# A change to a kernel

A Trainium2 kernel in raw Bass. Each change is traced through the code before it is run; then its result is given, and at the end why.

## The inputs

From the reference program:

~~~python
kernel_name = 'mk_vit_tower_d2_tok_img256_r4_cf2a62'
~~~

The reference program's inputs, by name, type and shape:

~~~text
x: float32 [4, 64, 64, 64]
L0_tok_qkv_w: float32 [192, 64]
L0_tok_qkv_b: float32 [192]
L0_tok_proj_w: float32 [64, 64]
L0_tok_proj_b: float32 [64]
L0_attn_W_qkv: float32 [192, 64]
L0_attn_W_proj: float32 [64, 64]
L0_attn_b_proj: float32 [64]
L0_attn_temperature: float32 [1]
L0_ffn_route_id: int32 [64]
L0_ffn_Wi: float32 [128, 64]
L0_ffn_bi: float32 [128]
L0_ffn_Wr: float32 [2, 16, 128, 128]
L0_ffn_br: float32 [2, 16, 128]
L0_ffn_Ws: float32 [2, 1, 128, 128]
L0_ffn_bs: float32 [2, 1, 128]
L0_ffn_Wo: float32 [64, 128]
L0_ffn_bo: float32 [64]
L1_attn_Wqkv: float32 [64, 192]
L1_attn_bqkv: float32 [192]
L1_ffn_weight: float32 [1, 8, 64, 64]
L1_ffn_proj_w: float32 [8, 64]
L1_ffn_proj_b: float32 [8]
L1_ffn_scale: float32 [1, 1, 64]
~~~

## The kernel

This version passes the check below. Parts that the changes do not touch are left out, as marked.

~~~python
from contextlib import ExitStack
import numpy as np
import concourse.bass as bass
from concourse import mybir
F32 = mybir.dt.float32
BF16 = mybir.dt.bfloat16
I32 = mybir.dt.int32
ALU = mybir.AluOpType
ACT = mybir.ActivationFunctionType
AX = mybir.AxisListType
P = 128
B, H, W, C = 4, 64, 64, 64
NH, HD = 8, 8
TOK = B * H * W
TILES = TOK // P
WIN = 8
QP = 4
NQ = QP * QP
HALF = 3
KS = QP + 2 * HALF
NKL = KS * KS
NKT = WIN * WIN
NC = W // QP
GUARD = 16
EDGES = GUARD + HALF * W
FLAT = B * H * W + 2 * EDGES
LEAD = 5
EDGE = (C - 1, 0)
HOT = (0, 1)
BIG = 1.0e9
TINY = 2.0 ** -126
HID, NEXP, NLAY = 128, 16, 2
NG = 8
EPS = 1e-5
ALPHA = 0.99
STRIPS = H // QP
def head_rows():
    r = np.arange(P)
    return r // 32, r % 32 // HD, r % HD
def key_order():
    order = []
    for first, n in ((3, QP), (7, 3), (0, 3)):
        order += [r * KS + first + k for r in range(KS) for k in range(n)]
    return order
def shape_tables():
# ... lines 46 to 50 left out
    _, use, d = head_rows()
# ... lines 52 to 80 left out
    t["edge"] = np.tile(edge.reshape(STRIPS, 2, 8, NKL)[:, :, :, order].reshape(STRIPS, 2, 8 * NKL), (B, 1, 1))
# ... lines 82 to 91 left out
    t["decay_q"] = np.tile((ALPHA ** (i + 1) / np.sqrt(C))[None, :], (P, 2)).astype(np.float32)
# ... lines 93 to 104 left out
def build(nc, a, out):
    ctx = ExitStack()
    with ctx:
        def sb(name, shape, dt=F32):
            return ctx.enter_context(nc.sbuf_tensor(name, shape, dt))
        def sem(name):
            return ctx.enter_context(nc.semaphore(name))
        bank = {n: ctx.enter_context(nc.psum_tensor("ps_" + n, [P, 512], F32)) for n in ("T", "J1", "AV", "OT")}
        double = [ctx.enter_context(nc.psum_tensor("ps_D%d" % n, [P, 1024], F32)) for n in range(2)]
# ... lines 114 to 169 left out
        PARTS = 96
# ... lines 171 to 173 left out
        k_d = nc.dram_tensor("k_d", (C, FLAT), F32, kind="Internal").ap()
        v_d = nc.dram_tensor("v_d", (FLAT, C), F32, kind="Internal").ap()
        q_d = nc.dram_tensor("q_d", (NSTRIP, P, P), F32, kind="Internal").ap()
# ... lines 177 to 190 left out
        def named(prefix, *names):
            return {n: sem(prefix + "_" + n) for n in names}
        def times(count, most=None):
            if isinstance(count, int):
                return max(min(count, most) if most else count, 0) + 1
            return count + 1
        s_settled = sem("settled")
        def settle(eng):
            eng.sem_inc(s_settled, 1)
        T1 = named("tok", "x_in", "xT_ps", "xT_sb", "qk_ps", "rope_mul", "rope", "k_ps", "k_sb", "v_ps", "v_sb", "max_ps", "max_done", "top_ps", "top_sb",
                   "scores", "exp_done", "av_done", "rec_done", "attn_out", "proj", "h_done")
        T2 = named("loc", "q_in", "k_in", "edge_in0", "edge_in1", "v_in0", "v_in1", "q_block", "k_patch", "max_ps", "max_done", "maxT", "negmax",
                   "scores", "exp_done", "av_done", "rec_done", "attn_out", "proj", "h_done")
        L = named("pre", "stats", "mv", "veps", "rstd", "xn", "xT_ps", "xT_sb", "kq_ps", "v_ps", "k_sb", "q_sb", "v_sb", "stored0", "stored1",
                  "padded", "biased")
        FF = named("ffn", "stats", "mv", "veps", "rstd", "xn", "xT_ps", "xT_sb", "w_in", "hid_ps", "hid_sb", "biased", "out_ps", "h_done")
        RT = named("ret", "stats", "mv", "veps", "rstd", "xn", "xT_ps", "xT_sb", "uv_ps", "ud", "v", "kd", "s_ps", "sd", "state", "out_ps", "h_done")
        BN = named("bin", "stats", "mv", "veps", "rstd", "xn", "xs", "g_ps", "gates", "x_ps", "xg", "x_in", "w_ps", "sign", "clip",
                   "y_part", "ysum", "y_ps", "ys", "y", "stored")
        CREDIT = 4
        def credited(count):
            return count + 1 + CREDIT
# ... lines 213 to 215 left out
        def top_half(ap):
            return ap.bitcast(BF16).rearrange("p (n e) -> p n e", e=2)[:, :, 1]
        s_loc, m_loc = [bank["S0"], bank["S1"]], [bank["J2"], bank["MX"]]
        def rows_of(x):
            return slice(C * x, C * (x + 1))
        def window(ab, p):
            w = 4 * ab + p
            return slice(w * NKT, (w + 1) * NKT)
        def inside(i):
            return i if not isinstance(i, int) or 0 <= i < NSTRIP else None
        def staggered(eng, strips):
            for j in range(8):
                strips(j, j % 2)
            with eng.Fori(8, NSTRIP - 2, 2) as j:
                strips(j, 0)
                strips(j + 1, 1)
            for j in range(NSTRIP - 2, NSTRIP + 7):
                strips(j, j % 2)
        def ring(n, par):
            return double[(n + par) % 2]
        def unit(k, par):
            return ring(k - 1 if k < 6 else k, par)
        def strips_ahead(eng, front, strip):
            front()
            strip(0, 0)
            strip(0, 1)
            full = (NSTRIP - LEAD - 1) // 2
            with eng.Fori(1, full) as j:
                strip(j, 0)
                strip(j, 1)
            for j in range(full, NSTRIP // 2):
                strip(j, 0)
                strip(j, 1)
        def ahead(j, par):
            i = j * 2 + par
            m = i + LEAD
            return m if not isinstance(i, int) or m < NSTRIP else None
        def made(j, par):
            i = j * 2 + par
            return min(i + LEAD + 1, NSTRIP) if isinstance(i, int) else i + LEAD + 1
        def pairs(eng, part, end=1):
            part(0, 0)
            part(0, 1)
            with eng.Fori(1, NT // 2 - end) as j:
                part(j, 0)
                part(j, 1)
            for j in range(NT // 2 - end, NT // 2):
                part(j, 0)
                part(j, 1)
        def after(j, par):
            return (j, 1) if par == 0 else (j + 1, 0)
        def before(j, par):
            return (j, 0) if par == 1 else (j - 1, 1)
        NT = TOK // 512
        NS = TOK // 256
        def value_rows(i, group):
            first, n = ((0, QP), (1, 3), (NC - 1, 3))[group]
            src = v_d[bass.ds(i * (QP * W) + GUARD + first, NC), :]
            return bass.AP(src.tensor, src.offset, [[W * C, KS], [NC * C, n], [1, NC * C]])
        def value_keys(par, group):
            at, n = ((0, QP), (QP * KS, 3), (7 * KS, 3))[group]
            return v_patch[at:at + KS * n, par, :, :].rearrange("k a c -> k (a c)")
        block = ctx.enter_context(nc.Block())
        @block.sync
        def _(sp):
# ... lines 281 to 293 left out
            def x_in(i):
                sp.wait_ge(T1["xT_ps"], times(i))
                sp.dma_start(xin[:, :, :], x_v[:, bass.ds(i * 4, 4), :]).then_inc(T1["x_in"], 16)
# ... lines 297 to 323 left out
            def stored(pair, par):
                sp.wait_ge(L["stored%d" % par], times((pair + 1) * 48))
            def keys_in(i):
                sp.wait_ge(T2["k_patch"], times(i * 2))
                settle(sp)
                for x in range(2):
                    sp.dma_start(key_st[rows_of(x), :], k_d[:, bass.ds(i * (QP * W) + GUARD - 8 + 8 * x, KS * W + 8)]).then_inc(T2["k_in"], 16)
                sp.wait_ge(T2["q_block"], times(i))
                settle(sp)
                sp.dma_start(q_st[:, :], q_d[bass.ds(i, 1), :, :].rearrange("a r n -> (a r) n")).then_inc(T2["q_in"], 16)
            def edge_in(i, par):
                sp.wait_ge(T2["scores"], credited((i - 1) * 2))
                settle(sp)
                sp.dma_start(key_rows[EDGE[0]:C + EDGE[1] + 1, par, :], a["edge"][bass.ds(i, 1), :, :].rearrange("a x n -> (a x) n")).then_inc(T2["edge_in%d" % par], 16)
            def front():
                store_rows(0, 0)
                store_rows(1, 1)
                sp.wait_ge(L["padded"], times(16 * 4))
                stored(0, 0)
                stored(0, 1)
                keys_in(0)
                store_rows(2, 0)
            def strip(j, par):
                i = j * 2 + par
                flat = isinstance(i, int)
                edge_in(i, par)
                if not flat or i + 2 < NS:
                    stored(j + 1, par)
                if not flat or i + 1 < NS:
                    keys_in(i + 1)
                if not flat or i + 3 < NS:
                    store_rows(i + 3, 1 - par)
# ... lines 356 to 358 left out
            def weights_in(i):
                sp.wait_ge(FF["hid_sb"], times(i * 3))
                settle(sp)
                e = sp.value_load(route_x[0:1, bass.ds(i, 1)], min_val=0, max_val=NEXP)
                sp.dma_start(w_exp[:, :, :], experts[:, :, bass.ds(e, 1), :].rearrange("p l a n -> p l (a n)")).then_inc(FF["w_in"], 16)
            def store(i):
                sp.wait_ge(BN["y"], times(i + 1))
                settle(sp)
                sp.dma_start(o_v[:, bass.ds(i * 2, 2), :], yo[:, :, :]).then_inc(BN["stored"], 16)
            def spread_in(g, par):
                sp.wait_ge(BN["xg"], times(g + 1))
                sp.wait_ge(BN["w_ps"], times((g - 1) * 8))
                for part in range(3):
                    for n in range(4):
                        sp.dma_start(x_parts[par][32 * part:32 * (part + 1), 1024 * n:1024 * (n + 1)], xg[32 * n:32 * (n + 1), :]).then_inc(BN["x_in"], 16)
            def strips(j, par):
                if not isinstance(j, int) or j < NS:
                    weights_in(j)
                p, g = inside(j - 7), inside(j - 4)
                if p is not None:
                    store(p)
                if g is not None:
                    spread_in(g, par)
# ... lines 382 to 386 left out
        def _(gp):
# ... lines 388 to 411 left out
            def patches(buf):
                v = buf[:, :]
                near = bass.AP(v.tensor, v.offset + 8, [list(v.ap[0]), [1, 8], [NC, QP * KS]])
                far = bass.AP(v.tensor, v.offset + 9, [list(v.ap[0]), [1, 8], [NC - 2, 2], [W, KS], [NC, 3]])
                return near, far
            def inv_std(name, q, i):
                _, _, veps, rstd = ln_sb[name]
                gp.wait_ge(q["veps"], times(i + 1))
                gp.tensor_tensor(rstd[:, :], veps[:, :], minus_half[:, 0:veps.shape[1]], ALU.pow).then_inc(q["rstd"], 1)
            def norm_and_bias(m):
                inv_std("pre", L, m)
                bias_rows(m)
            def bias_rows(m):
                gp.wait_ge(L["xn"], times((m + 1) * 2))
                settle(gp)
                gp.tensor_tensor(h[:, bass.ds(m * 2, 2), :], h[:, bass.ds(m * 2, 2), :],
                                 bias2[:, :].rearrange("p (a c) -> p a c", a=1).broadcast_to((P, 2, C)), ALU.add).then_inc(L["biased"], 1)
            def strip_patches(i, par):
                gp.wait_ge(T2["q_in"], times((i + 1) * 16))
                gp.wait_ge(T2["scores"], credited((i - 1) * 2))
                settle(gp)
                gp.tensor_tensor(q_block[:, par, :].rearrange("c (p h q) -> c p h q", h=NH, q=NQ),
# ... lines 434 to 442 left out
            def front():
                for m in range(LEAD + 1):
                    norm_and_bias(m)
                gp.wait_ge(T1["scores"], times(NT * 2))
                strip_patches(0, 0)
                strip_patches(1, 1)
            def strip(j, par):
                i = j * 2 + par
                m = made(j, par)
                nxt = not isinstance(i, int) or i + 2 < NS
                if not isinstance(m, int) or m < NS:
                    inv_std("pre", L, m)
                if nxt:
                    strip_patches(i + 2, par)
                if not isinstance(m, int) or m < NS:
                    bias_rows(m)
# ... lines 459 to 478 left out
        def _(pe):
            def turn(src, width, n, q, k):
                settle(pe)
                for t in range(n):
                    mm = pe.transpose(bank["T"][0:width, t * P:(t + 1) * P], src(t), ident[:, :])
                mm.then_inc(q[k], 1)
            pe.sem_inc(T2["scores"], CREDIT)
            pe.sem_inc(T2["av_done"], CREDIT)
            for stage in (FF, RT, BN):
# ... lines 488 to 493 left out
            def tok_turn(i):
                pe.wait_ge(T1["x_in"], times((i + 1) * 16))
                pe.wait_ge(T1["rope_mul"], times((i - 1) * 2 + 1))
                pe.wait_ge(T1["v_sb"], times(i * 4))
                turn(lambda t: xin[:, t, :], C, 4, T1, "xT_ps")
            def tok_qk(i):
                pe.wait_ge(T1["xT_sb"], times(i + 1))
                pe.wait_ge(T1["rope_mul"], times(i * 2))
                pe.wait_ge(T1["k_sb"], times(i * 2))
                settle(pe)
                pe.matmul(bank["T"][:, :], w_qk[:, :], xT[:, :], start=True, stop=True)
                pe.matmul(bank["J1"][:, :], w_qk_swap[:, :], xT[:, :], start=True, stop=True).then_inc(T1["qk_ps"], 1)
            def tok_keys(i, par):
                pe.wait_ge(T1["rope"], times(i + 1))
                settle(pe)
                pe.matmul(bank["J1"][:, :], key_shift[:, :], rot[:, par, :], start=True, stop=True).then_inc(T1["k_ps"], 1)
            def tok_v(i):
                pe.wait_ge(T1["rope_mul"], times(i * 2 + 1))
                settle(pe)
                for p in range(4):
                    for ab in range(2):
                        mm = pe.matmul(bank["T"][C * ab:C * (ab + 1), p * C:(p + 1) * C], xT[0:C, window(ab, p)], w_v1[0:C, :], start=True, stop=True)
                mm.then_inc(T1["v_ps"], 1)
# ... lines 517 to 530 left out
            def tok_top(i):
                pe.wait_ge(T1["max_done"], times((i + 1) * 4))
                settle(pe)
                pe.transpose(s_tok[3][:, 0:P], top1[:, :, :].rearrange("q j n -> q (j n)"), ident[:, :]).then_inc(T1["top_ps"], 1)
            def tok_scores(i, par):
                pe.wait_ge(T1["top_sb"], times(i + 1))
                settle(pe)
                for g in range(2):
                    for p in range(4):
                        for e in range(2):
# ... lines 541 to 546 left out
                            for j in (2 * g, 2 * g + 1):
                                r = slice(32 * j, 32 * (j + 1))
                                for ab in range(2):
                                    m = slice(C * ab, C * (ab + 1))
                                    mm = pe.matmul(s_tok[j][m, at], k_tok[par][r, e, window(ab, p)], rot[r, par, window(ab, p)], start=False, stop=True)
                    mm.then_inc(T1["scores"], 1)
            def tok_values(i, par):
                pe.wait_ge(T1["exp_done"], times(i * 4 + 4))
# ... lines 555 to 568 left out
            def tok_project(i):
                pe.wait_ge(T1["attn_out"], times(i + 1))
                pe.wait_ge(T1["h_done"], times(i))
                settle(pe)
                for y in range(4):
                    for y2 in range(2):
                        for ab in range(2):
                            at = 32 * (2 * y2 + ab)
                            mm = pe.matmul(bank["OT"][at:at + 32, y * C:(y + 1) * C], aT1[:, 32 * (2 * y + y2):32 * (2 * y + y2 + 1)],
                                           w_p1_rows[:, ab, :], start=True, stop=True)
                mm.then_inc(T1["proj"], 1)
# ... lines 580 to 607 left out
            def pre_turn(m):
                pe.wait_ge(L["xn"], times((m + 1) * 2))
                pe.wait_ge(L["xT_sb"], times(m))
                settle(pe)
                for t in range(2):
                    mm = pe.transpose(bank["T"][0:C, 256 + t * P:256 + (t + 1) * P], xn[:, t, :], ident[:, :])
                mm.then_inc(L["xT_ps"], 1)
            def pre_values(m, par):
                pe.wait_ge(L["xT_sb"], times(m + 1))
                pe.wait_ge(L["v_sb"], times(m))
                settle(pe)
                for t in range(2):
                    mm = pe.matmul(bank["OT"][:, 256 + t * C:256 + (t + 1) * C], xnp[:, par, :].rearrange("c (n t) -> c t n", t=2)[:, t, :], w_v2[:, :], start=True, stop=True)
                mm.then_inc(L["v_ps"], 1)
            def pre_keys(m, par, added):
                pe.wait_ge(L["k_sb"], times(m))
                pe.wait_ge(L["q_sb"], times(m))
                pe.wait_ge(T2["h_done"], times(added))
                settle(pe)
                pe.matmul(bank["J1"][:, 256:512], w_kq2[:, :], xnp[:, par, :], start=True, stop=True).then_inc(L["kq_ps"], 1)
            def peak(j, par, g):
                i = j * 2 + par
                if g == 0:
                    pe.wait_ge(T2["q_block"], times(i + 1))
                    pe.wait_ge(T2["k_patch"], times((i + 1) * 2))
                    pe.wait_ge(T2["edge_in%d" % par], times((j + 1) * 16))
                pe.wait_ge(T2["max_done"], times(i * 4 + 2 * g))
                settle(pe)
                n = 4 * NKL
                for x in range(2):
                    pe.matmul(m_loc[x][:, 0:n], top_half(q_rows[rows_of(x), :]), top_half(key_rows[rows_of(x), par, g * n:(g + 1) * n]), start=True, stop=False)
                for u in range(4):
                    for x in range(2):
                        at = 4 * g + u
                        mm = pe.matmul(m_loc[x][:, u * NKL:(u + 1) * NKL], top_half(q_block[rows_of(x), par, at * P:(at + 1) * P]),
                                       top_half(key_patch[rows_of(x), par, at * NKL:(at + 1) * NKL]), start=False, stop=u == 3)
                mm.then_inc(T2["max_ps"], 1)
            def turn_maxima(i, turned):
                pe.wait_ge(L["xT_sb"], times(turned))
                pe.wait_ge(T2["max_done"], times((i + 1) * 4))
                pe.wait_ge(T2["negmax"], times(i))
                pe.transpose(bank["T"][:, 0:P], m_sb[:, :], ident[:, :]).then_inc(T2["maxT"], 1)
            def scores(j, par, g):
                i = j * 2 + par
                if g == 0:
                    pe.wait_ge(T2["negmax"], times(i + 1))
                pe.wait_ge(T2["exp_done"], times(i * 4 + 2 * g))
                settle(pe)
                for u in range(4):
                    for x in range(2):
                        at = 4 * g + u
                        pe.matmul(s_loc[x][0:NKL, u * P:(u + 1) * P], top_half(key_rows[rows_of(x), par, at * NKL:(at + 1) * NKL]), mT[rows_of(x), par, :],
                                  start=True, stop=False)
                    for x in range(2):
                        at = 4 * g + u
                        mm = pe.matmul(s_loc[x][0:NKL, u * P:(u + 1) * P], key_patch[rows_of(x), par, at * NKL:(at + 1) * NKL],
                                       q_block[rows_of(x), par, at * P:(at + 1) * P], start=False, stop=True)
                mm.then_inc(T2["scores"], 1)
            def values(j, par, g):
                i = j * 2 + par
                if g == 0:
                    pe.wait_ge(T2["v_in%d" % par], times((j + 1) * 48))
                    pe.wait_ge(T2["attn_out"], times(i))
                    pe.wait_ge(L["v_sb"], times(made(j, par)))
                pe.wait_ge(T2["exp_done"], times(i * 4 + 2 * g + 2))
                settle(pe)
                sums = bank["OT"][:, 0:P].rearrange("m (r p c) -> m p r c", r=QP, c=QP)
                attn = bank["AV"][:, :].rearrange("m (a r p c) -> m p a r c", a=4, r=QP, c=QP)
                for hd in range(4):
                    for x in range(2):
                        for e in range(2):
                            m = slice(32 * (2 * x + e), 32 * (2 * x + e + 1))
                            at = prob1[0:NKL, 2 * g + x, :].rearrange("k (p h r c) -> k h p r c", p=4, h=NH, r=QP)[:, 4 * e + hd, :, :, :]
                            pe.matmul(sums[m, 4 * g:4 * g + 4, :, :], ones_h[0:NKL, hd, :], at, start=hd == 0, stop=hd == 3)
                for u in range(4):
                    for x in range(2):
                        for e in range(2):
                            m = slice(32 * (2 * x + e), 32 * (2 * x + e + 1))
                            at = prob1[0:NKL, 2 * g + x, u * P + C * e:u * P + C * (e + 1)].rearrange("k (a r c) -> k a r c", a=4, r=QP)
                            mm = pe.matmul(attn[m, 4 * g + u, :, :, :], v_patch[:, par, 8 * x + 4 * g + u, 32 * e:32 * (e + 1)], at, start=True, stop=True)
                mm.then_inc(T2["av_done"], 1)
            def project(i, taken):
                pe.wait_ge(L["k_sb"], times(taken))
                pe.wait_ge(L["q_sb"], times(taken))
                pe.wait_ge(T2["attn_out"], times(i + 1))
                pe.wait_ge(T2["h_done"], times(i))
                settle(pe)
                for t in range(2):
                    for a4 in range(4):
                        for r in (2 * t, 2 * t + 1):
                            for x in range(2):
                                at = C * (r % 2) + 32 * x
                                mm = pe.matmul(bank["J1"][at:at + 32, t * C:(t + 1) * C], aT1[rows_of(x), a4 * P + 32 * r:a4 * P + 32 * (r + 1)],
                                               w_p2[rows_of(x), a4, :], start=a4 == 0, stop=a4 == 3)
                mm.then_inc(T2["proj"], 1)
            def front():
                for m in range(LEAD):
                    pre_turn(m)
                    pre_values(m, m % 2)
                    pre_keys(m, m % 2, 0)
                peak(0, 0, 0)
                peak(0, 0, 1)
                turn_maxima(0, LEAD)
            def strip(j, par):
                i = j * 2 + par
                m = ahead(j, par)
                first, last = isinstance(i, int) and i == 0, isinstance(i, int) and i == NS - 1
                scores(j, par, 0)
                if not last:
                    peak(*after(j, par), 0)
                if m is not None:
                    pre_turn(m)
                if not first:
                    project(i - 1, min(i + LEAD, NS) if isinstance(i, int) else i + LEAD)
                if m is not None:
                    pre_values(m, 1 - par)
                scores(j, par, 1)
                if not last:
                    peak(*after(j, par), 1)
                values(j, par, 0)
                if m is not None:
                    pre_keys(m, 1 - par, i)
                if not last:
                    turn_maxima(i + 1, made(j, par))
                values(j, par, 1)
            strips_ahead(pe, front, strip)
            project(NS - 1, NS)
            pe.matmul(bank["AV"][:, C:C + P], w_qT[:, :], w_kT[:, :], start=True, stop=True).then_inc(s_qk, 1)
            def strips(j, par):
                f, r, g, n, q, p = (inside(j - k) for k in (1, 2, 4, 5, 6, 7))
                turns = min(max(j, 0), NSTRIP + 3) if isinstance(j, int) else j
                def weights(k, half, d):
                    settle(pe)
                    for oh in range(2):
                        for a in range(2):
                            at = (2 * (k % 2) + a) * 4 + k // 2
                            mm = pe.matmul(d[:, a * 512 + oh * 256:a * 512 + (oh + 1) * 256], w_parts[:, at, oh, :, :].rearrange("r i o -> r (i o)"),
                                           x_parts[half][:, at * 256:(at + 1) * 256], start=True, stop=True)
                    mm.then_inc(BN["w_ps"], 1)
                def signed(q, k):
                    if k == 1:
                        pe.wait_ge(BN["clip"], times(q + 1))
                    else:
                        pe.wait_ge(BN["sign"], times(q * 7 + (k if k else 1)))
                def reduce(q, pair):
                    if pair == 0:
                        signed(q, 0)
                    signed(q, 2 * pair + 1)
                    settle(pe)
                    for k in (2 * pair, 2 * pair + 1):
                        for cg in range(4):
                            mm = pe.matmul(bank["AV"][32 * cg:32 * (cg + 1), 0:256], lane_sum[:, int(k == 1), :], sgn[:, k % 4, cg * 256:(cg + 1) * 256],
                                           start=k == 0, stop=k == 7)
                    mm.then_inc(BN["y_part"], 1)
                if q is not None:
                    if isinstance(q, int) and q == 0:
                        pe.wait_ge(BN["xg"], times(2))
                    else:
                        signed(q - 1, 7)
                    weights(1, par, unit(1, par))
                if p is not None:
                    reduce(p, 3)
                if f is not None or g is not None:
                    if f is not None:
                        pe.wait_ge(FF["xn"], times((f + 1) * 2))
                    if g is not None:
                        pe.wait_ge(BN["xn"], times((g + 1) * 2))
                        pe.wait_ge(BN["gates"], times(g))
                    if p is not None:
                        pe.wait_ge(BN["ys"], times(p))
                    pe.wait_ge(FF["xT_sb"], times(j - 1))
                    settle(pe)
                    for t in range(2):
                        mm = pe.transpose(bank["T"][:, t * P:(t + 1) * P], xn_fg[:, t, :], ident[:, :])
                    mm.then_inc(FF["xT_ps"], 1)
                if q is not None:
                    signed(q, 0)
                    weights(2, par, unit(2, par))
                if q is not None:
                    signed(q, 1)
                    weights(3, par, unit(3, par))
                if f is not None or g is not None:
                    pe.wait_ge(FF["xT_sb"], times(turns))
                    if f is not None:
                        pe.wait_ge(FF["h_done"], times(f))
                    if g is not None:
                        pe.wait_ge(BN["xs"], times(g + 1))
                    settle(pe)
                    if f is not None:
                        pe.matmul(bank["J1"][:, 0:256], w_i[0:C, :], xfgT[0:C, :], start=True, stop=True).then_inc(FF["hid_ps"], 1)
                    if g is not None:
                        pe.matmul(bank["T"][:, 0:256], w_gate[C:P, :], xfgT[C:P, :], start=True, stop=True).then_inc(BN["g_ps"], 1)
                if q is not None:
                    pe.wait_ge(BN["ysum"], times(q))
                    reduce(q, 0)
                if r is not None:
                    pe.wait_ge(RT["xn"], times((r + 1) * 2))
                    pe.wait_ge(RT["h_done"], times(r))
                    settle(pe)
                    for t in range(2):
                        mm = pe.transpose(bank["OT"][:, t * P:(t + 1) * P], xn_r[:, t, :], ident[:, :])
                    mm.then_inc(RT["xT_ps"], 1)
# ... lines 810 to 897 left out
        def _(act):
# ... lines 899 to 901 left out
            def tok_turned(i):
                act.wait_ge(T1["xT_ps"], times(i + 1))
                act.activation(xT[0:C, :].rearrange("c (n r w) -> c n r w", n=8, r=WIN),
                               bank["T"][0:C, :].rearrange("c (r n w) -> c n r w", n=8, r=WIN), ACT.Copy).then_inc(T1["xT_sb"], 1)
            def tok_keys(i, par):
                act.wait_ge(T1["k_ps"], times(i + 1))
                for e in range(2):
                    act.activation(k_tok[par][:, e, :], bank["J1"][:, :], ACT.Copy, scale=head_row[:, e:e + 1]).then_inc(T1["k_sb"], 1)
            def tok_v(i, par):
                act.wait_ge(T1["v_ps"], times(i + 1))
                act.wait_ge(T1["av_done"], times(i - 1))
                for ab in range(2):
                    for e in range(2):
                        m = slice(C * ab, C * (ab + 1))
                        at = HD * (2 * e + ab)
                        act.activation(v_tok[par][m, :, 4 * e:4 * e + 4, at:at + HD],
                                       bank["T"][m, 0:256].rearrange("k (p h d) -> k p h d", p=4, d=HD)[:, :, 4 * e:4 * e + 4, :], ACT.Copy).then_inc(T1["v_sb"], 1)
            def tok(j, par):
                i = j * 2 + par
                last = isinstance(i, int)
                act.wait_ge(T1["top_ps"], times(i + 1))
                act.activation(top1_T[:, :], s_tok[3][:, 0:P], ACT.Copy, scale=-1.0).then_inc(T1["top_sb"], 1)
                act.wait_ge(T1["av_done"], times(i))
                for n in range(4):
                    act.wait_ge(T1["scores"], times(i * 2 + n // 2 + 1))
                    act.activation(prob1[:, n, :], s_tok[n][:, :], ACT.Exp).then_inc(T1["exp_done"], 1)
                if not last or i + 1 < NT:
                    tok_keys(i + 1, 1 - par)
                    tok_v(i + 1, 1 - par)
                if not last or i + 2 < NT:
                    tok_turned(i + 2)
            tok_turned(0)
            tok_keys(0, 0)
            tok_v(0, 0)
            tok_turned(1)
            pairs(act, tok)
            act.wait_ge(s_later, 16 * NLATER)
            act.wait_ge(s_const, NCONST)
            def pre_turned(m, par):
                act.wait_ge(L["xT_ps"], times(m + 1))
                act.wait_ge(L["kq_ps"], times(m - 1))
                act.activation(xnp[0:C, par, :].rearrange("c (r b q) -> c r b q", r=QP, b=QP),
                               bank["T"][0:C, 256:512].rearrange("c (r q b) -> c r b q", r=QP, b=QP), ACT.Copy).then_inc(L["xT_sb"], 1)
            def pre_values(m, pair, par):
                act.wait_ge(L["v_ps"], times(m + 1))
                act.wait_ge(L["stored%d" % par], times(pair * 48))
                act.activation(v_sb[:, par, :, :], bank["OT"][:, 256:384].rearrange("p (t c) -> p t c", t=2), ACT.Copy).then_inc(L["v_sb"], 1)
            def pre_keys(m, pair, par):
                act.wait_ge(L["kq_ps"], times(m + 1))
                act.wait_ge(L["stored%d" % par], times(pair * 48))
                act.activation(kpad[:, par, :], bank["J1"][0:C, 256:512], ACT.Copy).then_inc(L["k_sb"], 1)
            def neg_max(i, par):
                act.wait_ge(T2["maxT"], times(i + 1))
                act.activation(mT[:, par, :], bank["T"][:, 0:P], ACT.Copy, scale=-1.0).then_inc(T2["negmax"], 1)
            def front():
                for m in range(LEAD):
                    pre_turned(m, m % 2)
                    pre_values(m, m // 2, m % 2)
                    pre_keys(m, m // 2, m % 2)
                neg_max(0, 0)
                act.wait_ge(T1["av_done"], times(NT))
                act.wait_ge(L["padded"], times(16 * 4))
                for par in range(2):
                    act.wait_ge(L["stored%d" % par], times(48))
                for group in range(3):
                    values_in(0, 0, group)
            def values_in(i, par, group):
                act.wait_ge(T2["av_done"], credited((i - 1) * 2))
                settle(act)
                act.dma_start(value_keys(par, group), value_rows(i, group)).then_inc(T2["v_in%d" % par], 16)
            def strip(j, par):
                i = j * 2 + par
                m = ahead(j, par)
                more = not isinstance(i, int) or i + 1 < NS
                def weights(g):
                    act.wait_ge(T2["scores"], credited(i * 2 + g + 1))
                    act.wait_ge(T2["av_done"], credited((i - 1) * 2 + g + 1))
                    for x in range(2):
                        act.activation(prob1[0:NKL, 2 * g + x, :], s_loc[x][0:NKL, :], ACT.Exp).then_inc(T2["exp_done"], 1)
                weights(0)
                if m is not None:
                    pre_turned(m, 1 - par)
                if not isinstance(i, int) or i + 2 < NS:
                    act.wait_ge(L["stored%d" % par], times((j + 2) * 48))
                if more:
                    values_in(i + 1, 1 - par, 0)
                if m is not None:
                    pre_values(m, j + 2 + par, 1 - par)
                if more:
                    values_in(i + 1, 1 - par, 1)
                weights(1)
                if m is not None:
                    pre_keys(m, j + 2 + par, 1 - par)
                if more:
                    neg_max(i + 1, 1 - par)
                    values_in(i + 1, 1 - par, 2)
            strips_ahead(act, front, strip)
            def strips(j, par):
                f, r, g, q, p = (inside(j - k) for k in (1, 2, 4, 6, 7))
                def sign(k):
                    act.wait_ge(BN["w_ps"], times(q * 8 + k + 1))
                    act.wait_ge(BN["y_part"], times(q * 4 + k // 2 - 1))
                    act.activation(sgn[:, k % 4, :], unit(k, par)[:, :], ACT.Sign).then_inc(BN["sign"], 1)
                if q is not None:
                    sign(0)
                if p is not None:
                    act.wait_ge(BN["y_part"], times(p * 4 + 4))
                    act.wait_ge(BN["y_ps"], times(p))
                    act.activation(ysum[:, :], bank["AV"][:, 0:256], ACT.Copy).then_inc(BN["ysum"], 1)
                if f is not None or g is not None:
                    act.wait_ge(FF["xT_ps"], times(j))
                    act.activation(xfgT[:, :], bank["T"][:, 0:256], ACT.Copy).then_inc(FF["xT_sb"], 1)
                if g is not None:
                    act.wait_ge(BN["x_ps"], times(g))
                    act.activation(xs[:, :], bank["T"][:, 0:256], ACT.Sign).then_inc(BN["xs"], 1)
                if q is not None:
                    sign(2)
                if f is not None:
                    act.wait_ge(FF["hid_ps"], times(f * 3 + 1))
                    act.activation(hidT[:, 0, :], bank["J1"][:, 0:256], ACT.Relu, bias=b_i[:, 0:1]).then_inc(FF["hid_sb"], 1)
                if r is not None:
                    act.wait_ge(RT["xT_ps"], times(r + 1))
                    act.activation(xrT[:, :], bank["OT"][:, 0:256], ACT.Copy).then_inc(RT["xT_sb"], 1)
                if q is not None:
                    sign(3)
                if f is not None:
                    act.wait_ge(FF["hid_ps"], times(f * 3 + 2))
                    act.activation(hidT[:, 1, :], bank["J1"][:, 0:256], ACT.Relu, bias=w_exp[:, 0, HID:HID + 1]).then_inc(FF["hid_sb"], 1)
                if q is not None:
                    sign(4)
                if r is not None:
                    act.wait_ge(RT["ud"], times(r + 1))
                    act.activation(v3[:, :, :], bank["OT"][:, 256:384].rearrange("p (t c) -> p t c", t=2), ACT.Copy).then_inc(RT["v"], 1)
                if q is not None:
                    sign(5)
                if f is not None:
                    act.wait_ge(FF["hid_ps"], times(f * 3 + 3))
                    act.activation(hidT[:, 2, :], bank["J1"][:, 0:256], ACT.Relu, bias=w_exp[:, 1, HID:HID + 1]).then_inc(FF["hid_sb"], 1)
                if q is not None:
                    for k in range(6, 8):
                        sign(k)
            staggered(act, strips)
        @block.vector
        def _(dve):
            def moments(name, q, i, src):
                stats, mv, veps, _ = ln_sb[name]
                n = stats.shape[1]
                for t in range(n):
                    dve.bn_stats(stats[:, t, :], src(t)).then_inc(q["stats"], 1)
                for t in range(n):
                    dve.wait_ge(q["stats"], times(i * n + t + 1))
                    settle(dve)
                    dve.bn_aggr(mv[:, t, :], stats[:, t, :]).then_inc(q["mv"], 1)
                dve.wait_ge(q["mv"], times((i + 1) * n))
                dve.tensor_scalar(veps[:, :], mv[:, :, 1], EPS, None, ALU.add).then_inc(q["veps"], 1)
            def normalize(name, q, i, src, dst, turned, count):
                _, mv, _, rstd = ln_sb[name]
                dve.wait_ge(q["rstd"], times(i + 1))
                dve.wait_ge(turned, times(count))
                for t in range(mv.shape[1]):
                    s = src(t)
                    d = dst(t)
                    if len(d.shape) == 3:
                        s = s.rearrange("p (a c) -> p a c", a=1).broadcast_to((P, 2, C))
                    dve.tensor_scalar(d, s, mv[:, t, 0:1], rstd[:, t:t + 1], ALU.subtract, ALU.mult).then_inc(q["xn"], 1)
            def rows(t0, n):
                return h[:, bass.ds(t0, n), :]
            def row(t0):
                return lambda t: h[:, bass.ds(t0 + t, 1), :].rearrange("p a c -> p (a c)")
            dve.wait_ge(s_w, 16 * NFIRST)
            dve.wait_ge(s_const, NFIRST_CONST)
            dve.wait_ge(s_bias, 1)
            dve.tensor_copy(bias1[:, :], bank["AV"][:, 0:C]).then_inc(s_bias, 1)
            dve.wait_ge(s_bias, 2)
            def routes():
                dve.wait_ge(s_later, 16 * NLATER)
                dve.wait_ge(s_const, NCONST)
                dve.tensor_copy(route_f[:, :], route_i[:, :]).then_inc(s_parts, 1)
                dve.tensor_scalar(route_ok[:, :], route_i[:, :], 0.0, None, ALU.is_ge).then_inc(s_route, 1)
                dve.wait_ge(s_route, 1)
                dve.scalar_tensor_tensor(out=route_ok[:, :], in0=route_i[:, :], scalar=float(NEXP), in1=route_ok[:, :], op0=ALU.is_lt, op1=ALU.mult).then_inc(s_route, 1)
                dve.wait_ge(s_route, 2)
                dve.scalar_tensor_tensor(out=route_f[:, :], in0=route_i[:, :], scalar=-float(NEXP), in1=route_ok[:, :], op0=ALU.add, op1=ALU.mult).then_inc(s_parts, 1)
                dve.wait_ge(s_parts, 2)
                dve.tensor_scalar(route_x[:, :], route_f[:, :], float(NEXP), None, ALU.add).then_inc(s_route, 1)
            def tok_rope(i, par):
                dve.wait_ge(T1["qk_ps"], times(i + 1))
                dve.wait_ge(T1["rope"], times(i))
                dve.tensor_tensor(t_cos[:, :], bank["T"][:, :], cos[:, :], ALU.mult).then_inc(T1["rope_mul"], 1)
                dve.tensor_tensor(t_sin[:, :], bank["J1"][:, :], sin[:, :], ALU.mult).then_inc(T1["rope_mul"], 1)
                dve.wait_ge(T1["rope_mul"], times((i + 1) * 2))
                dve.wait_ge(T1["scores"], times((i - 1) * 2))
                dve.tensor_tensor(rot[:, par, :], t_cos[:, :], t_sin[:, :], ALU.add).then_inc(T1["rope"], 1)
            def tok_rows(i):
                dve.wait_ge(T1["proj"], times(i + 1))
                settle(dve)
                dve.tensor_tensor(rows(i * 4, 4), bank["OT"][:, 0:256].rearrange("p (t c) -> p t c", t=4),
                                  bias1[:, :].rearrange("p (a c) -> p a c", a=1).broadcast_to((P, 4, C)), ALU.add).then_inc(T1["h_done"], 1)
            def tok_normalize(i):
                dve.wait_ge(T1["av_done"], times(i + 1))
                dve.reciprocal(rec1[:, :], bank["AV"][:, 256:512]).then_inc(T1["rec_done"], 1)
                dve.wait_ge(T1["rec_done"], times(i + 1))
                dve.wait_ge(T1["proj"], times(i))
                dve.tensor_tensor(aT1[:, 0:256].rearrange("r (y p x) -> r p y x", y=WIN, p=4),
                                  bank["AV"][:, 0:256].rearrange("r (p y x) -> r p y x", p=4, y=WIN),
                                  rec1[:, :].rearrange("r (p y x) -> r p y x", p=4, y=WIN), ALU.mult).then_inc(T1["attn_out"], 1)
            def tok_max(i):
                dve.wait_ge(T1["top_ps"], times(i))
                for j in range(4):
                    dve.wait_ge(T1["max_ps"], times(i * 2 + j // 2 + 1))
                    dve.tensor_reduce(top1[:, j, 0:NH], s_tok[j][:, :].rearrange("q (w k) -> q w k", k=NKT), AX.X, ALU.max).then_inc(T1["max_done"], 1)
            def tok(j, par):
                i = j * 2 + par
                last = isinstance(i, int)
                if not last or i + 1 < NT:
                    tok_max(i + 1)
                if not last or i:
                    tok_rows(i - 1)
                if not last or i + 2 < NT:
                    tok_rope(i + 2, par)
                tok_normalize(i)
            tok_rope(0, 0)
            tok_max(0)
            tok_rope(1, 1)
            pairs(dve, tok)
            tok_rows(NT - 1)
            routes()
            def pre_norm(m):
                normalize("pre", L, m, row(m * 2), lambda t: xn[:, t, :], L["xT_ps"], m)
            def pre_moments(m):
                moments("pre", L, m, row(m * 2))
            def pre_queries(m, pair, par):
                dve.wait_ge(L["kq_ps"], times(m + 1))
                dve.wait_ge(L["stored%d" % par], times(pair * 48))
                dve.tensor_scalar(q_sb[C:P, par, :].rearrange("c (p r w) -> c p r w", p=16, r=QP),
                                  bank["J1"][C:P, 256:512].rearrange("c (r w p) -> c p r w", p=16, r=QP),
                                  temp[C:P, :], float(HD ** -0.5), ALU.mult, ALU.mult).then_inc(L["q_sb"], 1)
            def maxima(i, g):
                dve.wait_ge(T2["max_ps"], times(i * 2 + g + 1))
                dve.wait_ge(T2["maxT"], times(i))
                for x in range(2):
                    dve.tensor_reduce(m_sb[:, C * x + HOT[x] + 4 * g:C * x + HOT[x] + 4 * g + 4], m_loc[x][:, 0:4 * NKL].rearrange("p (u n) -> p u n", u=4),
                                      AX.X, ALU.max).then_inc(T2["max_done"], 1)
            def weigh(i):
                dve.wait_ge(T2["av_done"], credited((i + 1) * 2))
                dve.reciprocal(rec2[:, :], bank["OT"][:, 0:P]).then_inc(T2["rec_done"], 1)
                dve.wait_ge(T2["rec_done"], times(i + 1))
                dve.wait_ge(T2["proj"], times(i))
                dve.tensor_tensor(aT1[:, :].rearrange("m (a n) -> m a n", a=4), bank["AV"][:, :].rearrange("m (a n) -> m a n", a=4),
                                  rec2[:, :].rearrange("m (a n) -> m a n", a=1).broadcast_to((P, 4, P)), ALU.mult).then_inc(T2["attn_out"], 1)
            def residual(i):
                dve.wait_ge(L["biased"], times(i + 1))
                dve.wait_ge(T2["proj"], times(i + 1))
                dve.tensor_tensor(rows(i * 2, 2), bank["J1"][:, 0:128].rearrange("p (t c) -> p t c", t=2), rows(i * 2, 2), ALU.add).then_inc(T2["h_done"], 1)
            def front():
                pre_moments(0)
                pre_norm(0)
                pre_moments(1)
                for m in range(LEAD):
                    pre_norm(m + 1)
                    if m + 2 <= LEAD:
                        pre_moments(m + 2)
                    pre_queries(m, m // 2, m % 2)
                maxima(0, 0)
                maxima(0, 1)
            def strip(j, par):
                i = j * 2 + par
                m = ahead(j, par)
                nxt = made(j, par)
                more = not isinstance(nxt, int) or nxt < NS
                first, last = isinstance(i, int) and i == 0, isinstance(i, int) and i == NS - 1
                if not last:
                    maxima(i + 1, 0)
                if not first:
                    residual(i - 1)
                if more:
                    pre_moments(nxt)
                if not last:
                    maxima(i + 1, 1)
                if more:
                    pre_norm(nxt)
                if m is not None:
                    pre_queries(m, j + 2 + par, 1 - par)
                weigh(i)
            strips_ahead(dve, front, strip)
            residual(NS - 1)
            dve.wait_ge(T2["h_done"], times(NS))
            def add_rows(i, ps, q):
                dve.tensor_tensor(rows(i * 2, 2), bank[ps][:, 0:128].rearrange("p (t c) -> p t c", t=2), rows(i * 2, 2), ALU.add).then_inc(q["h_done"], 1)
            def gate_weights(j):
                if j == 0:
                    dve.tensor_copy(spread[:, :], spread_f[:, :]).then_inc(s_placed, 1)
                    dve.tensor_copy(lane_sum[:, 0, :], lane_sum_f[:, :]).then_inc(s_placed, 1)
                    dve.tensor_scalar(lane_sum[:, 1, :], lane_sum_f[:, :], 1.0 / TINY, None, ALU.mult).then_inc(s_placed, 1)
                    dve.tensor_copy(half_sum[:, :], half_sum_f[:, :]).then_inc(s_qk, 1)
                    dve.wait_ge(s_qk, 2)
                    dve.tensor_copy(w_qk3[:, :], bank["AV"][:, C:C + P]).then_inc(s_qk, 1)
                    dve.wait_ge(s_gate_w, 16)
                    dve.tensor_copy(w_high, w_bin).then_inc(s_placed, 1)
                    dve.wait_ge(s_placed, 4)
                    dve.tensor_tensor(w_rest, w_bin, w_high, ALU.subtract).then_inc(s_placed, 1)
                if j == 1:
                    dve.wait_ge(s_placed, 5)
                    dve.tensor_copy(w_mid, w_rest).then_inc(s_placed, 1)
                    dve.tensor_copy(w_sel[0:32, :], w_high[0:32, :]).then_inc(s_placed, 1)
                if j == 2:
                    dve.wait_ge(s_placed, 7)
                    dve.tensor_tensor(w_sel[64:96, :], w_rest[64:96, :], w_mid[64:96, :], ALU.subtract).then_inc(s_placed, 1)
                    dve.tensor_copy(w_sel[32:64, :], w_mid[32:64, :]).then_inc(s_placed, 1)
                if j == 3:
                    dve.wait_ge(s_placed, 9)
                if j in (3, 4):
                    for lane in (2 * j - 6, 2 * j - 5):
                        dve.tensor_scalar(w_parts[0:PARTS, :, :, lane, :], w_sel.rearrange("p (n h o) -> p n h o", n=16, h=2),
                                          lane_mask[0:PARTS, lane:lane + 1], None, ALU.mult).then_inc(s_placed, 1)
            def strips(j, par):
                e, f, r, b, g, q, p = (inside(j - k) for k in (0, 1, 2, 3, 4, 6, 7))
                turns = min(max(j, 0), NSTRIP + 3) if isinstance(j, int) else j
                if q is not None:
                    dve.wait_ge(BN["w_ps"], times(q * 8 + 2))
                    dve.wait_ge(BN["y_part"], times(q * 4 - 1))
                    dve.tensor_scalar(sgn[:, 1, :], unit(1, par)[:, :], -TINY, TINY, ALU.max, ALU.min).then_inc(BN["clip"], 1)
                if r is not None:
                    normalize("ret", RT, r, row(r * 2), lambda t: xn_r[:, t, 0:C], RT["xT_ps"], r)
                    dve.wait_ge(RT["s_ps"], times(r))
                    dve.wait_ge(RT["xn"], times((r + 1) * 2))
                    dve.tensor_scalar(kd3[:, 0, 0:C + 1], xn_r[:, 0, 0:C + 1], decay_k[:, :], None, ALU.mult).then_inc(RT["kd"], 1)
                    dve.tensor_scalar(kd3[:, 1, 0:C + 1], xn_r[:, 1, 0:C + 1], decay_k[:, :], keep[:, 0, bass.ds(r, 1)], ALU.mult, ALU.mult).then_inc(RT["kd"], 1)
                if b is not None:
                    dve.wait_ge(RT["out_ps"], times(b + 1))
                    dve.tensor_tensor(rows(b * 2, 2), bank["OT"][:, 256:384].rearrange("p (t c) -> p t c", t=2), rows(b * 2, 2), ALU.add).then_inc(RT["h_done"], 1)
                if g is not None:
                    dve.wait_ge(BN["g_ps"], times(g + 1))
                    dve.wait_ge(BN["xg"], times(g))
                    dve.tensor_scalar(gates[:, :], bank["T"][:, 0:256], b_gate[:, 0:1], 0.0, ALU.add, ALU.is_gt).then_inc(BN["gates"], 1)
                if b is not None:
                    dve.wait_ge(RT["h_done"], times(b + 1))
                    settle(dve)
                    moments("bin", BN, b, row(b * 2))
                if e is not None:
                    moments("ffn", FF, e, row(e * 2))
                if r is not None:
                    dve.wait_ge(RT["uv_ps"], times(r + 1))
                    dve.tensor_tensor(ud3[:, :], bank["OT"][:, 0:256], decay_q[:, :], ALU.mult).then_inc(RT["ud"], 1)
                if p is not None:
                    dve.wait_ge(BN["y_ps"], times(p + 1))
                    dve.wait_ge(BN["y"], times(p))
                    dve.tensor_tensor(ys[:, :, :], bank["T"][:, 256:256 + 2 * C].rearrange("p (t c) -> p t c", t=2),
                                      scale_bc[:, :].rearrange("p (a c) -> p a c", a=1).broadcast_to((P, 2, C)), ALU.mult).then_inc(BN["ys"], 1)
                if e is not None:
                    normalize("ffn", FF, e, row(e * 2), lambda t: xn_fg[:, t, 0:C], FF["xT_ps"], turns)
                if b is not None:
                    normalize("bin", BN, b, row(b * 2), lambda t: xn_fg[:, t, C:P], FF["xT_ps"], turns)
                if g is not None:
                    dve.wait_ge(BN["x_ps"], times(g + 1))
                    dve.wait_ge(BN["gates"], times(g + 1))
                    dve.wait_ge(BN["x_in"], times(g * 192))
                    dve.tensor_tensor(xg[:, :].rearrange("r (n t) -> r n t", n=4), ring(5, par)[:, :].rearrange("r (n t) -> r n t", n=4),
                                      gates[:, :].rearrange("r (a t) -> r a t", a=1).broadcast_to((P, 4, 256)), ALU.mult).then_inc(BN["xg"], 1)
                if p is not None:
                    dve.wait_ge(BN["ys"], times(p + 1))
                    dve.wait_ge(BN["stored"], times(p * 16))
                    dve.tensor_tensor(yo[:, :, :], ys[:, :, :], rows(p * 2, 2), ALU.add).then_inc(BN["y"], 1)
                if r is not None:
                    dve.wait_ge(RT["s_ps"], times(r + 1))
                    dve.wait_ge(RT["state"], times(r * 2))
                    dve.scalar_tensor_tensor(out=state[:, 2 * par + 1, :], in0=state[:, 2 * par, :], scalar=float(ALPHA ** P),
                                             in1=bank["OT"][:, 384:384 + C], op0=ALU.mult, op1=ALU.add).then_inc(RT["state"], 1)
# ... lines 1270 to 1286 left out
NFIRST, NLATER, NFIRST_CONST = 12, 32, 9
NSTRIP = TOK // 256
NCONST = 20
def _with_bias(w, b):
    return np.concatenate([w, b[None, :]], 0)
def kernel(x, L0_tok_qkv_w, L0_tok_qkv_b, L0_tok_proj_w, L0_tok_proj_b, L0_attn_W_qkv, L0_attn_W_proj, L0_attn_b_proj,
# ... lines 1293 to 1300 left out
    j, use, d = head_rows()
# ... lines 1302 to 1314 left out
    arr["w_p2"] = np.tile(np.where(part, n(L0_attn_W_proj).T[:, None, :], np.float32(0.0)), (2, 1, 1))
# ... lines 1316 to 1326 left out
    arr["w_gate"] = np.pad(np.tile(n(L1_ffn_proj_w).T, (1, P // NG)), ((C, 0), (0, 0)))
    arr["b_gate"] = np.tile(n(L1_ffn_proj_b), P // NG).reshape(P, 1)
    arr["w_bin"] = np.tile(n(L1_ffn_weight)[0].reshape(NG, 4, 4, 4, C).transpose(3, 0, 2, 1, 4).reshape(32, -1), (3, 1))
# ... lines 1330 to 1334 left out
    for k, v in arr.items():
        v = np.ascontiguousarray(v)
        arrays["in_" + k] = v
        aps[k] = nc.dram_tensor("in_" + k, v.shape, mybir.dt.from_np(v.dtype), kind="ExternalInput").ap()
    o = nc.dram_tensor("out_0", (B, H * W, C), F32, kind="ExternalOutput").ap()
# ... lines 1340 to 1342 left out
~~~

## The check

Each version is built for the chip and then run in the instruction-level simulator with its race detector on. The run must end, and the outputs must be finite and agree with the reference within bounds. A version can fail by a data race, a semaphore race, a deadlock, NaN or inf, wrong values, a read of memory that it has not written, or a refusal by the build. The simulator fills memory that was never written with NaN and refuses most reads of bytes that still belong to an earlier tile.

## Change 1, to the kernel above

~~~diff
--- before.py
+++ after.py
@@ -717,11 +717,11 @@
                     peak(*after(j, par), 0)
                 if m is not None:
                     pre_turn(m)
+                scores(j, par, 1)
+                if m is not None:
+                    pre_values(m, 1 - par)
                 if not first:
                     project(i - 1, min(i + LEAD, NS) if isinstance(i, int) else i + LEAD)
-                if m is not None:
-                    pre_values(m, 1 - par)
-                scores(j, par, 1)
                 if not last:
                     peak(*after(j, par), 1)
                 values(j, par, 0)
@@ -985,12 +985,10 @@
                     act.wait_ge(L["stored%d" % par], times((j + 2) * 48))
                 if more:
                     values_in(i + 1, 1 - par, 0)
-                if m is not None:
-                    pre_values(m, j + 2 + par, 1 - par)
-                if more:
                     values_in(i + 1, 1 - par, 1)
                 weights(1)
                 if m is not None:
+                    pre_values(m, j + 2 + par, 1 - par)
                     pre_keys(m, j + 2 + par, 1 - par)
                 if more:
                     neg_max(i + 1, 1 - par)
@@ -1172,16 +1170,16 @@
                 first, last = isinstance(i, int) and i == 0, isinstance(i, int) and i == NS - 1
                 if not last:
                     maxima(i + 1, 0)
+                if more:
+                    pre_moments(nxt)
                 if not first:
                     residual(i - 1)
-                if more:
-                    pre_moments(nxt)
                 if not last:
                     maxima(i + 1, 1)
+                if m is not None:
+                    pre_queries(m, j + 2 + par, 1 - par)
                 if more:
                     pre_norm(nxt)
-                if m is not None:
-                    pre_queries(m, j + 2 + par, 1 - par)
                 weigh(i)
             strips_ahead(dve, front, strip)
             residual(NS - 1)
~~~

### Trace

1. The diff's hunks, in order.
   - PE `strip`: `scores(j, par, 1)` and `pre_values` (bank OT, columns 256:384) now precede `project(i - 1, ...)` (bank J1; waits on `attn_out`, `h_done`, `k_sb`, `q_sb`).
   - ACT `strip`: `values_in(..., 1)` rises above `weights(1)`; `pre_values` (reads OT, writes `v_sb`) falls below it.
   - DVE `strip`: `pre_moments(nxt)` moves before `residual(i - 1)`; `pre_queries` (J1 to `q_sb`) moves before `pre_norm(nxt)`.

2. Does PE still advance? Take i = 6, m = 11. `scores(.,1)` needs `exp_done` 26, which ACT's `weights(0)` supplies. `pre_values(11)` needs `xT_sb` 12 from `pre_turned(11)` and `v_sb` 11 from the previous strip. `project(5, 11)` needs `k_sb` and `q_sb` 11, `attn_out` 6 and `h_done` 5, all owed by strip 5 or earlier. `values(.,0)` needs `v_sb` 12. ACT reaches that after `weights(1)`, which needs the fourteenth scores increment, now issued earlier on PE. No cycle appears here.

3. Does the DVE order close a cycle? `pre_queries(11)` waits for `kq_ps` 12, from PE `pre_keys(11)`. That follows `values(.,0)` and needs `h_done` 6, from `residual(5)` earlier in the same DVE strip. `residual(5)` needs `proj` 6, which PE issues before `peak(.,1)`. `pre_norm(12)` needs `xT_ps` 12, already issued, and `rstd` 13, which GpSimd computes from `veps` of the preceding `pre_moments(12)`. Its result is needed by PE's `pre_turn(12)` in strip 7. The queue drains.

4. Do the moved moments damage rows or statistics? At i = 6, `pre_moments(12)` reads rows 24 and 25 while `residual(5)` writes 10 and 11. `pre_norm(11)` read `mv` and `rstd` in strip 5, and precedes the new moments on DVE. The ordinary waits on `stats` and `mv` remain.

5. Is ACT's later `pre_values` protected against PE's `values`, which writes OT columns 0:128? Group 0 has `pe.wait_ge(L["v_sb"], times(made(j, par)))`; made is 12, so ACT's OT read of item 11 has completed. At i = 0, made is 6 and m is 5. This pair closes.

6. The other reader of OT is `weigh(i)`: `dve.reciprocal(rec2[:, :], bank["OT"][:, 0:P])`, over all 128 partitions. PE's `pre_values` writes OT columns 256:384, also over 128 partitions. Bytes differ but the bank and quadrants coincide. The Trainium skill's PSUM page says two engines on the same bank and quadrant collide even at disjoint columns. What orders `weigh(5)` before `pre_values(11)` in strip 6? Formerly `project(5, ...)` came first and held `pe.wait_ge(T2["attn_out"], times(i + 1))` with its i = 5, i.e. 6. That increment comes from the multiply after the reciprocal. Now this wait follows the OT write.

7. Could another wait imply it indirectly? Checking the waits before `pre_values(11)`:
   - `scores(6,0)`: `negmax` 7 comes from ACT in strip 5, after `turn_maxima(6)`, needing `max_done` 28. DVE made those in strip 5 before `weigh(5)`.
   - `peak(7,0)`: `max_done` 28, the same. Its `q_block`, `k_patch` and edge inputs come from GpSimd and SP, whose printed waits are on scores, transfers and patches. Parts of `strip_patches` and `store_rows` are left out.
   - `pre_turn(11)`: `xn` 24 comes from `pre_norm(11)`, still before `weigh(5)` on DVE.
   - `scores(6,1)`: `exp_done` 26 comes through `weights(0)`, needing `av_done` 11, a PE increment. It proves attention values were produced, not that DVE read them.
   - `pre_values`: `xT_sb` 12 and `v_sb` 11 come from ACT; its copies in strip 5 wait on PE or stores, never on `attn_out`.
   The latest `attn_out` wait behind PE is in `values` of strip 5, count 5, which covers `weigh(4)` only. No printed edge reaches `weigh(5)`.

8. The first trip has no predecessor. Strip 1 already exposes the pair: `pre_values(6)` against `weigh(0)`, and it recurs while m exists; the last is m = 63 at i = 58, against `weigh(57)`. ACT's OT read in `pre_values` hangs on `v_ps`, so it too loses its order after the DVE read. `weights(1)` adds only `scores` and `av_done`, both PE's.

9. J1 stays guarded: `project` waits for `k_sb` and `q_sb`, and `pre_keys` waits for `h_done` i. The earlier `values_in` group 1 keeps its own `av_done` wait, so `v_patch` is not overwritten early. Prob and score banks retain their `exp_done` waits.

10. The forecast is an unordered PE write and DVE read in PSUM bank OT, met from strip 1. Usual timing may separate them by many matmuls, so a detector judging only actual overlap could miss it. No deadlock or value fault ranks ahead of it.

Verdict before the run: it fails with a data race (chance of passing: 17 in 100).

### Result

The version failed with a data race.

~~~text
PsumBankConflict: PSUM bank conflict (core 0): PE WRITE(ps_OT) and the earlier DVE READ(ps_OT) both use PSUM bank 3, partitions 0-31, and nothing orders them: the earlier instruction is DVE instruction #390 and engine PE is only synchronized with DVE instructions through #389.
Prior Instruction I-8515 : DVE Reciprocal wait:S[loc_av_done]>=7 out=[dt.float32@rec2_set:[[128, 128], [1, 128]]] in=[dt.float32@ps_OT_set:[[512, 128], [1, 128]]]  update:S[loc_rec_done]++1
Current Instruction I-3377 :  PE Matmult out=[dt.float32@ps_OT_set+256:[[512, 128], [1, 64]]] in=[dt.float32@w_v2_set:[[64, 128], [1, 64]], dt.float32@xnp_set:[[512, 128], [2, 128]]] start_tensor_calc=True stop_tensor_calc=True tile_size=(128, 128) tile_position=(0, 0) 
~~~

## Trying a fix

Step 6 found this fault; step 8 places its start. `loc_av_done` >= 7 is `credited(2)`, so DVE #390 (I-8515) is `weigh(0)`'s reciprocal. I-3377 writes OT from column 256 in `pre_values(6)`. PE is synchronized only through #389; it needs `attn_out` `times(i)` first.

~~~diff
--- before.py
+++ after.py
@@ -720,4 +720,5 @@
                 scores(j, par, 1)
                 if m is not None:
+                    pe.wait_ge(T2["attn_out"], times(i))
                     pre_values(m, 1 - par)
                 if not first:
~~~

The wait orders `weigh(i - 1)` before the OT write, and through `v_ps` before ACT's read. The moved order stays. `weigh(i - 1)` needs only work that PE issued in the previous strip, and `project` already needs the same count, so no cycle appears. At i = 0 the count is 1, as in `values`. J1 keeps its guards. The risk left is a second fault in the moved ACT or DVE lines that this one hid. Chance of passing: 91 in 100.

The patched version passed the check.

The pass confirms that the `attn_out` wait supplies the missing order and that no second fault was hidden; the patched version was not run on a chip. The patch cures the fault and keeps every moved line. It gives up letting `pre_values` start before `weigh(i - 1)` is done. No other printed place needs mending. The forecast's "needs only work that PE issued" is false: `pre_norm`, ahead of `weigh` on DVE, also waits for GpSimd's `rstd`.

## Why change 1 failed

The deciding rule is the Trainium skill's PSUM page, enforced by the checker: two engines on one bank and quadrant must be ordered even at disjoint columns. Before the change, the wait inside `project` stood ahead of the OT write and protected it. On a chip an actual overlap would raise `PSUM_COLLISION` and could spoil the reciprocal's read. Strip 1's scores, peak and `pre_turn` stand ahead of the write on PE, but they order nothing against `weigh(0)`. The version was not run on a chip, so whether the two ever meet there is not known.

The trace in hindsight. Step 6 decided it, step 7 completed it by testing the earlier PE waits, and step 8 placed the first pair where the message has it. Recounting gives `xn` 24, `max_done` 28, `attn_out` 5 and the last exposed trip i = 58 with m = 63, all as written, as counts before the offset that `times` adds. Step 1 is false on one point: `values_in(..., 1)` already stood above `weights(1)` before the change, and it rose only above ACT's `pre_values`. Step 7 is loose on another: `xT_sb` 12 comes from `pre_turned(11)` in ACT's strip 6, not strip 5, though that copy also waits only on PE. Its list of GpSimd's printed waits is also short: `inv_std(11)`, ahead of `strip_patches(7)` in that queue, waits for `veps`, which DVE makes in `pre_moments(11)`, still before `weigh(5)`. None of these slips touches the verdict. Step 7 rested partly on the omitted lines of `strip_patches` and `store_rows`; the message confirms that they supply no edge for the pair in strip 1. Step 10's doubt about a detector that judges only actual overlap is settled: the checker objects to the missing order. The patched version keeps the PE, ACT and DVE reorderings, so their clearance in steps 2 to 5 and 9 agrees with its pass.

To carry over. When a matmul is moved ahead of a call on PE, list the waits inside that call and check whether one of them was the only proof that another engine had finished with the same quadrants of the matmul's PSUM bank, even at other columns.
